# A change to a kernel

A Trainium2 kernel in raw Bass. Each change is traced through the code before it is run; then its result is given, and at the end why.

## The inputs

From the reference program:

~~~python
kernel_name = 'mk_conv_preact_d2_conv_nchw256_r4_2b1e96'
~~~

The reference program's inputs, by name, type and shape:

~~~text
x: float32 [32, 64, 56, 56]
L0_conv_dw_weight: float32 [64, 1, 3, 3]
L0_conv_prelu1_a: float32 [64]
L0_conv_bn1_gamma: float32 [64]
L0_conv_bn1_beta: float32 [64]
L0_conv_bn1_mean: float32 [64]
L0_conv_bn1_var: float32 [64]
L0_conv_pw_weight: float32 [64, 64]
L0_conv_prelu2_a: float32 [64]
L0_conv_bn2_gamma: float32 [64]
L0_conv_bn2_beta: float32 [64]
L0_conv_bn2_mean: float32 [64]
L0_conv_bn2_var: float32 [64]
L1_conv_W: float32 [576, 64]
L1_conv_b: float32 [576]
~~~

## The kernel

This version passes the check below. Parts that the changes do not touch are left out, as marked.

~~~python
from contextlib import ExitStack
import concourse.bass as bass
from concourse import mybir
F32 = mybir.dt.float32
BF16 = mybir.dt.bfloat16
FP16 = mybir.dt.float16
U32 = mybir.dt.uint32
ALU = mybir.AluOpType
ACT = mybir.ActivationFunctionType
AX = mybir.AxisListType
P = 128
RING = 4
X_RING = 3
EPS = 1e-5
def preact_involution_kernel(nc, x, dw, a1, gam1, bet1, mu1, var1, pw, a2, gam2, bet2, mu2, var2, W, b, out):
    B, C, H, WD = x.shape
    KK = 9
    NPIX = H * WD
    TILES = B * C // P
    ROWS = 7
    CH = ROWS * WD
    CHUNKS = H // ROWS
    QUARTERS = CHUNKS // 2
    QP = 2 * CH
    QR = 2 * ROWS
    HP, WP = H + 2, WD + 2
    UNITS = QUARTERS * KK
    SLOTS = 3
    JOBS = CHUNKS // 2
    N_GROUP = 2 * NPIX
    BUFS = 3
    PLANES = 9
    PAIR_K = KK - 1
# ... lines 34 to 36 left out
    with ExitStack() as ctx:
        def sb(name, shape, dt):
            return ctx.enter_context(nc.sbuf_tensor(name, shape, dt))
        def sem(name):
            return ctx.enter_context(nc.semaphore(name))
# ... lines 42 to 47 left out
        prod = sb("prod", [P, BUFS, PLANES, QP], F32)
# ... lines 49 to 62 left out
        ident_f32 = sb("ident_f32", [P, P], F32)
        w_t = sb("w_t", [P, KK, C], F32)
        bias = sb("bias", [P, KK], F32)
# ... lines 66 to 69 left out
        RAW = KK * C + C + 2 * KK
        raw = prod[:, 0, 0, 0:RAW]
        LARGE = KK * C + KK
# ... lines 73 to 75 left out
        tap_ps = ctx.enter_context(nc.psum_tensor("tap_ps", [P, SLOTS, 2, 512], F32))
        dw_ps = ctx.enter_context(nc.psum_tensor("dw_ps", [P, 2, 512], F32))
# ... lines 78 to 85 left out
        SUM1, SH1, NM1, SQ1, SHV1, VARIANCE1, RP1, QS, QB, B4, INV1, QS_ZS, MEAN1, CEN1, SUM0_B = range(14, 29)
# ... lines 87 to 90 left out
        def c_(n):
            return col[:, n:n + 1]
        def two(n):
            return col[:, n:n + 2]
        def p_(n):
            return prm[:, n:n + 1]
        signed_in, rows_in, w_in, prm_turned = sem("signed_in"), sem("rows_in"), sem("w_in"), sem("prm_turned")
        ident_ready, ident32_ready, pads_ready, half_ready = sem("ident_ready"), sem("ident32_ready"), sem("pads_ready"), sem("half_ready")
        rows_too, diag_ready = sem("rows_too"), sem("diag_ready")
        squared = sem("squared")
        x_first, sum0_half, signs_part = sem("x_first"), sem("sum0_half"), sem("signs_part")
        pool_set, dve_set, act_set = sem("pool_set"), sem("dve_set"), sem("act_set")
        var_eps_ready, rs_ready, signs_ready, signs_set = sem("var_eps_ready"), sem("rs_ready"), sem("signs_ready"), sem("signs_set")
        bias_ready, w_turned, pw_turned, k_ready, pwk_ready = sem("bias_ready"), sem("w_turned"), sem("pw_turned"), sem("k_ready"), sem("pwk_ready")
        consts_ready, w_copied = sem("consts_ready"), sem("w_copied")
        x_loaded = [sem(f"x_loaded{i}") for i in range(X_RING)]
        sum0_done, nm0_done, sq0_done, var0_done, r0_done = sem("sum0_done"), sem("nm0_done"), sem("sq0_done"), sem("var0_done"), sem("r0_done")
        signs_done, inv_z_done, ratio_done = sem("signs_done"), sem("inv_z_done"), sem("ratio_done")
        sum1_done, nm1_done, sq1_done, var1_done, r1_done = sem("sum1_done"), sem("nm1_done"), sem("sq1_done"), sem("var1_done"), sem("r1_done")
        shuffled = [sem(f"shuffled_{name}") for name in ("mean0", "var0", "mean1", "var1")]
        pow0_done, pow1_done, r0_step, r1_step = sem("pow0_done"), sem("pow1_done"), sem("r0_step"), sem("r1_step")
        last_summed, last_added = sem("last_summed"), sem("last_added")
        q_done, inverse_done, b4_done = sem("q_done"), sem("inverse_done"), sem("b4_done")
        mirrored = [sem("mirrored0"), sem("mirrored1")]
        dw_ready, ab_done, pw_ready, relu_done, h_ready, x1_done = (
            sem("dw_ready"), sem("ab_done"), sem("pw_ready"), sem("relu_done"), sem("h_ready"), sem("x1_done"))
        taps_ready, prod_done = sem("taps_ready"), sem("prod_done")
        summed67, summed_wide, summed35, summed = sem("summed67"), sem("summed_wide"), sem("summed35"), sem("summed")
        folded, paired = [sem(f"folded{i}") for i in range(BUFS)], sem("paired")
        mean_added = sem("mean_added")
        stored = [sem("stored0"), sem("stored1")]
        def wait(eng, s, value):
            if value > 0:
                eng.wait_ge(s, value)
        class Tile:
            def __init__(self, n):
                self.n, self.slot, self.x_slot, self.par = n, n % RING, n % X_RING, n % 2
                self.first, self.last = n == 0, n == TILES - 1
            def count(self, per, plus=0):
                return self.n * per + plus
            def rounds(self, per=16):
                return (self.n // X_RING + 1) * per
        def tiles(place, g, delay=0):
            for n in range(TILES):
                if UNITS * n + EARLY.get(n, {}).get(place, COURSE[place]) + delay == g:
                    yield Tile(n)
        def jobs(g, delay):
            for j in range(JOBS):
                for t in tiles(f"job{j}", g, delay):
                    yield t, j
        def quarters(g, delay):
            qq, rest = divmod(g - delay, KK)
            if not rest and 0 <= qq < TILES * QUARTERS:
                yield Tile(qq // QUARTERS), qq % QUARTERS
        def taps(g):
            if 0 <= g < TILES * UNITS:
                yield Tile(g // UNITS), g % UNITS
        units = range(-2 * UNITS - 4, TILES * UNITS + 2 * UNITS)
        def quarter(t, qq):
            return t.n * QUARTERS + qq
        def dve_sums(t):
            return t.n == 1
        def on_pool(g):
            return g % QUARTERS in POOLED and g < (TILES - 1) * QUARTERS
        def pooled(g):
            return sum(on_pool(n) for n in range(g + 1))
        def kept(g):
            return g + 1 - pooled(g)
        def planes(g):
            return [prod[:, g % BUFS, n, :] for n in range(PLANES)]
        def in_ring(t, j):
            return t.first and j % 2 == 1
        def dw_banks(t, j):
            return tap_ps[:, slots["dw", j][0], :, :] if in_ring(t, j) else dw_ps[:, :, :]
        def slots_in_turn():
            freed, holder, found = {}, [None] * SLOTS, {}
            for g in units:
                for t, j in jobs(g, AB_DELAY):
                    if in_ring(t, j):
                        freed["dw", j] = len(freed)
                for t, j in jobs(g, X1_DELAY):
                    freed["job", t.count(JOBS, j)] = len(freed)
                for t, u in taps(g):
                    if u % KK != PAIR_K or on_pool(g // KK):
                        freed["tap", g] = len(freed)
                for t, qq in quarters(g, KK):
                    if not on_pool(quarter(t, qq)):
                        freed["tap", KK * quarter(t, qq) + PAIR_K] = len(freed)
            for g in units:
                uses = [("dw", j) for t, j in jobs(g, 0) if in_ring(t, j)] + [("tap", g) for _ in taps(g)] + [("job", t.count(JOBS, j)) for t, j in jobs(g, PW_DELAY)]
                for use in uses:
                    slot = min(range(SLOTS), key=lambda s: freed.get(holder[s], -1))
                    found[use] = slot, holder[slot]
                    holder[slot] = use
            return found
        slots = slots_in_turn()
        def rows3(ap):
            return ap.rearrange("p (a b) -> p a b", b=WD)
        def once(place, g):
            return PROLOGUE[place] == g
        def row(eng, n, v, landed=rows_in):
            eng.dma_start(prm_rows[n:n + 1, :].rearrange("o (s c) -> o s c", s=2),
                          v.rearrange("(o c) -> o c", o=1).unsqueeze(1).broadcast_to([1, 2, C])).then_inc(landed, 16)
        block = ctx.enter_context(nc.Block())
        @block.sync
        def _(sp):
            row(sp, 4, var1)
            sp.dma_start(dw_raw, dw.rearrange("c a i j -> c (a i j)").unsqueeze(0).broadcast_to([2, C, KK])).then_inc(signed_in, 16)
            sp.dma_start(pw_raw, pw.unsqueeze(0).broadcast_to([2, C, C])).then_inc(signed_in, 16)
# ... lines 200 to 207 left out
            def store(t, qq):
                alone = t.last and qq >= 2
                if not alone and qq % 2 == 0:
                    return
                if t.last and qq == QUARTERS - 1:
                    sp.wait_ge(last_summed, 2)
                else:
                    sp.wait_ge(summed, quarter(t, qq) + 1)
                first = qq if alone else qq - 1
                sp.dma_start(out_t[t.n, :, first * QP:(qq + 1) * QP].rearrange("p (q n) -> p q n", n=QP),
                             ob[:, first:qq + 1, :]).then_inc(stored[qq // 2], 16)
            def mirror_half(t, half):
                wait(sp, q_done, t.count(2, half + 1))
                for side in range(2):
                    own, other = slice(side * C, side * C + C), slice(P - C - side * C, P - side * C)
                    of_quarters = q[other, t.par, 1:1 + H, :].rearrange("p (q s r) w -> p q s r w", s=2, r=ROWS)
                    sp.dma_start(mirror[own, t.par, 2 * half:2 * half + 2, :, :],
                                 of_quarters[:, 2 * half:2 * half + 2, side, :, :]).then_inc(mirrored[half], 16)
            def load(t):
                sp.wait_ge(q_done, t.count(2, 2 - 2 * X_RING))
                sp.dma_start(xb[:, t.x_slot, :], x_t[t.n]).then_inc(x_loaded[t.x_slot], 16)
            for g in units:
                for t, qq in quarters(g, OUT_DELAY + 1):
                    store(t, qq)
                for half in range(2):
                    for t in tiles(f"q{half}", g, 1):
                        if half == 0:
                            wait(sp, taps_ready, t.count(UNITS, -UNITS))
                        mirror_half(t, half)
                for t in tiles("load", g):
                    if t.n >= X_RING:
                        load(t)
            sp.wait_ge(stored[0], 16 * TILES)
            sp.wait_ge(stored[1], 16 * (TILES + 1))
        @block.gpsimd
        def _(pool):
            pool.memset(ident_f32[:], 0.0).then_inc(pool_set, 1)
            pool.memset(ident[:], 0.0).then_inc(pool_set, 1)
            pool.memset(minus_half[:], -0.5).then_inc(pool_set, 1)
# ... lines 247 to 257 left out
            def s_(t, n):
                return st[:, t.slot, n:n + 1]
            def rstd(t, shuf, own, other, var, var_done, power, pow_done):
                wait(pool, shuf, t.count(1, 1))
                pool.tensor_scalar(s_(t, var), s_(t, own), s_(t, other), EPS * N_GROUP, ALU.add, ALU.add).then_inc(var_done, 1)
                wait(pool, var_done, t.count(1, 1))
                pool.tensor_tensor(s_(t, power), s_(t, var), minus_half[:, 0:1], ALU.pow).then_inc(pow_done, 1)
            def rstd0(t):
                rstd(t, shuffled[1], SQ0, SHV0, VAR0, var0_done, RP0, pow0_done)
            def rstd1(t):
                rstd(t, shuffled[3], SQ1, SHV1, VARIANCE1, var1_done, RP1, pow1_done)
            def fold(t, qq):
                g = quarter(t, qq)
                wait(pool, prod_done, KK * g + 6)
                pool.dma_start(prod[:, g % BUFS, 3:6, :], prod[:, g % BUFS, 0:3, :], accum_op=ALU.add,
                               max_dma_last_dim=6 * QP).then_inc(folded[g % BUFS], 16)
            def add_early(t, qq):
                g = quarter(t, qq)
                pr = planes(g)
                if not on_pool(g):
                    pool.wait_ge(paired, kept(g))
                    pool.tensor_tensor(pr[6], pr[6], pr[7], ALU.add).then_inc(summed67, 1)
            def add_wide(t, qq):
                g = quarter(t, qq)
                pr = prod[:, g % BUFS, :, :]
                pool.wait_ge(folded[g % BUFS], 16 * (g // BUFS + 1))
                if on_pool(g):
                    pool.wait_ge(mean_added, pooled(g))
                    pool.tensor_tensor(pr[:, 3:6, :], pr[:, 3:6, :], pr[:, 6:9, :], ALU.add).then_inc(summed_wide, 1)
                else:
                    pool.wait_ge(summed67, kept(g))
                    pool.tensor_tensor(pr[:, 3:5, :], pr[:, 3:5, :], pr[:, 5:7, :], ALU.add).then_inc(summed_wide, 1)
            def add35(t, qq):
                g = quarter(t, qq)
                pr = planes(g)
                if on_pool(g):
                    pool.wait_ge(summed_wide, g + 1)
                    pool.tensor_tensor(pr[3], pr[3], pr[5], ALU.add).then_inc(summed35, 1)
            def final(t, qq):
                g = quarter(t, qq)
                pr = planes(g)
                wait(pool, stored[qq // 2], t.count(16))
                if on_pool(g):
                    pool.wait_ge(summed35, pooled(g))
                else:
                    pool.wait_ge(summed_wide, g + 1)
                pool.tensor_tensor(ob[:, qq, :], pr[3], pr[4], ALU.add).then_inc(summed, 1)
            for g in units:
                for what, delay in ((fold, FOLD_DELAY), (add_early, EARLY_ADD_DELAY), (add_wide, WIDE_ADD_DELAY),
                                    (add35, LATE_ADD_DELAY), (final, OUT_DELAY)):
                    for t, qq in quarters(g, delay):
                        if not (t.last and qq == QUARTERS - 1):
                            what(t, qq)
                for t in tiles("rstd0", g):
# ... lines 312 to 315 left out
        def _(pe):
            pe.wait_ge(ident32_ready, 1)
            pe.wait_ge(rows_in, 16 * 7)
            pe.wait_ge(rows_too, 16 * 3)
            pe.matmul(tap_ps[:, 0, 0, 0:10], prm_rows[:], ident_f32[0:10, 0:10], start=True, stop=True).then_inc(prm_turned, 1)
            pe.wait_ge(ident_ready, 1)
            pe.wait_ge(signs_ready, 3)
            pe.matmul(tap_ps[:, 2, 0, 0:P], pw_block[:], ident_bf[:], start=True, stop=True)
            pe.matmul(tap_ps[:, 2, 0, P:2 * P], pw_block[:], ident_sg[:], start=True, stop=True).then_inc(pw_turned, 1)
            def turn_w():
                pe.wait_ge(w_in, 16 * 2)
                pe.wait_ge(ab_done, JOBS)
                for k in range(KK):
                    for side in range(2):
                        own = slice(side * C, side * C + C)
                        last = pe.matmul(dw_ps[own, k // 8, (k % 8) * C:(k % 8) * C + C], w_raw[own, k * C:k * C + C],
                                         ident_f32[own, own], start=True, stop=True)
                last.then_inc(w_turned, 1)
            def wait_slot(kind, number):
                before = slots[kind, number][1]
                if before is None:
                    return
                was, n = before
                if was == "dw":
                    pe.wait_ge(ab_done, n + 1)
                elif was == "job":
                    pe.wait_ge(x1_done, n + 1)
                elif n % KK == PAIR_K and not on_pool(n // KK):
                    pe.wait_ge(paired, kept(n // KK))
                else:
                    pe.wait_ge(prod_done, n + 1)
            def unit(t, u):
                qq, k = divmod(u, KK)
                g = t.count(UNITS, u)
                slot = slots["tap", g][0]
                wait_slot("tap", g)
                if g == 0:
                    pe.wait_ge(w_copied, 1)
                for half in range(2):
                    if u == half * UNITS // 2:
                        pe.wait_ge(mirrored[half], t.count(32, 32))
                for out_side in range(2):
                    for side in range(2):
                        own, to = slice(side * C, side * C + C), slice(out_side * C, out_side * C + C)
                        first = (2 * qq + side) * ROWS + 1
                        moving = q[own, t.par, first:first + ROWS, 1:1 + WD] if side == out_side else mirror[own, t.par, qq, :, 1:1 + WD]
                        mm = pe.matmul(rows3(tap_ps[to, slot, side, 0:CH]), w_t[own, k, :], moving, start=True, stop=True)
                mm.then_inc(taps_ready, 1)
            def add_to_last(k):
                g = TILES * QUARTERS - 1
                pe.wait_ge(ab_done, TILES * JOBS)
                pe.wait_ge(prod_done, KK * g + k + 1)
                for half in range(2):
                    mm = pe.matmul(dw_ps[:, half, 0:CH], ident_f32[:], prod[:, g % BUFS, k, half * CH:half * CH + CH],
                                   start=(k == 0), stop=(k == PAIR_K - 3))
                if k == PAIR_K - 3:
                    mm.then_inc(last_added, 1)
            def depthwise(t, j, taps):
                if t.n < 2 and taps.start == 0:
                    pe.wait_ge(signs_part, j + 1 if t.first else 5 + j // 2)
                    if t.n == 1 and j == 0:
                        pe.wait_ge(w_copied, 1)
                elif j == 0 and taps.start == 0:
                    pe.wait_ge(signs_done, t.count(1, -1))
                banks = dw_banks(t, j)
                if taps.start == 0:
                    if in_ring(t, j):
                        wait_slot("dw", j)
                    else:
                        wait(pe, ab_done, j - 1 if t.first else t.count(JOBS, j))
                for k in taps:
                    dy, dx = divmod(k, 3)
                    for image in range(2):
                        own = slice(image * C, image * C + C)
                        for chunk in range(2):
                            to = slice(chunk * C, chunk * C + C)
                            first = (2 * j + chunk) * ROWS + dy
                            mm = pe.matmul(rows3(banks[to, image, 0:CH]), dw_diag[own, k, own],
                                           signs[own, t.par, first:first + ROWS, dx:dx + WD],
                                           start=(k == 0), stop=(k == KK - 1))
                if taps.stop == KK:
                    mm.then_inc(dw_ready, 1)
            def pointwise(t, j):
                slot = slots["job", t.count(JOBS, j)][0]
                if t.first and j == 0:
                    pe.wait_ge(pwk_ready, 1)
                    pe.matmul(tap_ps[:, 2, 1, 0:1], pw_k[:], minus_k_terms[:], start=True, stop=True).then_inc(k_ready, 1)
                    pe.wait_ge(consts_ready, 1)
                wait_slot("job", t.count(JOBS, j))
                pe.wait_ge(ab_done, t.count(JOBS, j + 1))
                for n, pw_n in enumerate((pw_a, pw_b)):
                    for chunk in range(2):
                        own = slice(chunk * C, chunk * C + C)
                        for image in range(2):
                            to = slice(image * C, image * C + C)
                            mm = pe.matmul(tap_ps[to, slot, chunk, 0:CH], pw_n[own, own], ab[own, j % 2, n, image, :],
                                           start=(n == 0), stop=(n == 1))
                mm.then_inc(pw_ready, 1)
            def add_h(t, j):
                slot = slots["job", t.count(JOBS, j)][0]
                pe.wait_ge(relu_done, t.count(JOBS, j + 1))
                for n, pw_n in enumerate((pw_a_sg, pw_b_sg)):
                    for chunk in range(2):
                        own = slice(chunk * C, chunk * C + C)
                        for image in range(2):
                            to = slice(image * C, image * C + C)
                            mm = pe.matmul(tap_ps[to, slot, chunk, 0:CH], pw_n[own, own], ab[own, j % 2, n, image, :],
                                           start=False, stop=(n == 1), skip_group_check=True)
                mm.then_inc(h_ready, 1)
            pe.wait_ge(diag_ready, 1)
            for g in units:
                if once("turn_w", g):
                    turn_w()
                for t, u in taps(g):
                    unit(t, u)
                    if t.last and u in ADD_TO_LAST:
                        for k in ADD_TO_LAST[u]:
                            add_to_last(k)
                for part in range(3):
                    for t, j in jobs(g, part):
                        depthwise(t, j, range(3 * part, 3 * part + 3))
                for t, j in jobs(g, PW_DELAY):
                    pointwise(t, j)
                for t, j in jobs(g, ADD_H_DELAY):
                    add_h(t, j)
        @block.scalar
        def _(act):
            def acts(o, i, f, **kw):
                return nc.scalar.activation(o, i, f, **kw)
            for n, v in ((9, var2), (5, a2), (1, gam1), (3, mu1), (2, bet1), (6, gam2)):
                row(nc.scalar, n, v)
            act.wait_ge(signed_in, 16 * 2)
            act.wait_ge(half_ready, 1)
# ... lines 449 to 451 left out
            def s_(t, n):
                return st[:, t.slot, n:n + 1]
            junk = [None]
            def junk_free(done, value):
                if junk[0]:
                    act.wait_ge(*junk[0])
                junk[0] = done, value
            def conv_act(t, j):
                act.wait_ge(dw_ready, t.count(JOBS, j + 1))
                wait(act, h_ready, t.count(JOBS, j - 1))
                if t.first and j == 0:
                    act.wait_ge(signs_set, 1)
                banks = dw_banks(t, j)
                acts(ab[:, j % 2, 0, :, :], banks[:, :, 0:CH], ACT.Sign, scale=c_(A_SC), bias=c_(A_BI))
                acts(ab[:, j % 2, 1, :, :], banks[:, :, 0:CH], ACT.Sign, scale=c_(B_SC), bias=c_(B_BI)).then_inc(ab_done, 1)
            def relu_act(t, j):
                slot = slots["job", t.count(JOBS, j)][0]
                act.wait_ge(pw_ready, t.count(JOBS, j + 1))
                bank = tap_ps[:, slot, :, 0:CH]
                acts(bank, bank, ACT.Relu, scale=c_(NEG_D), bias=c_(NEG_DK)).then_inc(relu_done, 1)
            def sum0_first(t):
                for part, ready in ((SUM0, x_first), (SUM0_B, x_loaded[0])):
                    half = slice(part // SUM0_B * NPIX // 2, (part // SUM0_B + 1) * NPIX // 2)
                    act.wait_ge(ready, 16)
                    acts(unused[:, half], xb[:, 0, half], ACT.Copy, scale=-1.0 / N_GROUP, accum_out=s_(t, part)).then_inc(sum0_half, 1)
                act.wait_ge(sum0_half, 2)
                acts(s_(t, SUM0), s_(t, SUM0), ACT.Identity, bias=s_(t, SUM0_B)).then_inc(sum0_done, 1)
                junk[0] = sum0_half, 2
            def sum0(t):
                if t.first:
                    sum0_first(t)
                    return
                act.wait_ge(x_loaded[t.x_slot], t.rounds())
                junk_free(sum0_done, t.count(1, 1))
                acts(unused[:], xb[:, t.x_slot, :], ACT.Copy, scale=-1.0 / N_GROUP, accum_out=s_(t, SUM0)).then_inc(sum0_done, 1)
            def square0(t):
                junk_free(sq0_done, t.count(1, 1))
                acts(unused[:], xb[:, t.x_slot, :], ACT.Square, bias=s_(t, NM0), accum_out=s_(t, SQ0)).then_inc(sq0_done, 1)
            def sum1(t):
                act.wait_ge(x1_done, t.count(JOBS, JOBS))
                wait(act, sum1_done, t.count(1, 0))
                acts(scaled[:], sums[:, t.par, :], ACT.Identity, scale=s_(t, NEG_ZS), bias=s_(t, HALF_B),
                     accum_out=s_(t, SUM1)).then_inc(sum1_done, 1)
            def square1(t):
                act.wait_ge(shuffled[2], t.count(1, 1))
                acts(s_(t, NM1), s_(t, SUM1), ACT.Identity, bias=s_(t, SH1)).then_inc(nm1_done, 1)
                act.wait_ge(nm1_done, t.count(2, 1))
                acts(s_(t, CEN1), s_(t, ZB), ACT.Identity, bias=s_(t, NM1)).then_inc(nm1_done, 1)
                act.wait_ge(nm1_done, t.count(2, 2))
                junk_free(sq1_done, t.count(1, 1))
                acts(unused[:], xb[:, t.x_slot, :], ACT.Square, scale=s_(t, ZS), bias=s_(t, CEN1), accum_out=s_(t, SQ1)).then_inc(sq1_done, 1)
            def signs_second(a, z):
                acts(signs[:, 1, 1 + a:1 + z, 1:1 + WD], rows3(xb[:, 1, :])[:, a:z, :], ACT.Sign,
                     bias=s_(Tile(1), NM0)).then_inc(signs_part, 1)
            def sign0(t):
                if not dve_sums(t):
                    act.wait_ge(shuffled[0], t.count(1, 1))
                    acts(s_(t, NM0), s_(t, SUM0), ACT.Identity, bias=s_(t, SH0)).then_inc(nm0_done, 1)
                act.wait_ge(nm0_done, t.count(1, 1))
                if t.n == 1:
                    signs_second(0, 30)
                    return
                wait(act, dw_ready, t.count(JOBS, -JOBS))
                if t.first:
                    act.wait_ge(pads_ready, 4)
                    for n, (a, z) in enumerate(((0, 16), (16, 30), (30, 44), (44, H))):
                        done = acts(signs[:, 0, 1 + a:1 + z, 1:1 + WD], rows3(xb[:, 0, :])[:, a:z, :], ACT.Sign,
                                    bias=s_(t, NM0)).then_inc(signs_part, 1)
                    return
                acts(signs[:, t.par, 1:1 + H, 1:1 + WD], rows3(xb[:, t.x_slot, :]), ACT.Sign, bias=s_(t, NM0)).then_inc(signs_done, 1)
            def scales0(t):
                act.wait_ge(pow0_done, t.count(1, 1))
                if t.first:
                    act.wait_ge(consts_ready, 1)
                acts(s_(t, R0), s_(t, RP0), ACT.Copy, scale=float(N_GROUP) ** 0.5)
                acts(s_(t, ZS), s_(t, RP0), ACT.Copy, scale=float(N_GROUP) ** 0.5, bias=1.0).then_inc(r0_step, 1)
                act.wait_ge(r0_step, t.count(1, 1))
                acts(s_(t, ZB), s_(t, NM0), ACT.Identity, scale=s_(t, R0), bias=c_(Z_BI))
                acts(s_(t, NEG_ZS), s_(t, ZS), ACT.Copy, scale=-1.0 / N_GROUP).then_inc(r0_done, 1)
                act.wait_ge(r0_done, t.count(1, 1))
                acts(s_(t, HALF_B), s_(t, ZB), ACT.Copy, scale=-0.5 / JOBS)
            def q_pass(t):
                if t.first:
                    act.wait_ge(pads_ready, 8)
                    act.wait_ge(bias_ready, 1)
                act.wait_ge(pow1_done, t.count(1, 1))
                acts(s_(t, QS), s_(t, RP1), ACT.Copy, scale=float(N_GROUP) ** 0.5).then_inc(r1_step, 1)
                acts(s_(t, MEAN1), s_(t, NM1), ACT.Copy, scale=-1.0)
                act.wait_ge(r1_step, t.count(1, 1))
                acts(s_(t, QS_ZS), s_(t, QS), ACT.Copy, scale=s_(t, ZS))
                acts(s_(t, QB), s_(t, CEN1), ACT.Copy, scale=s_(t, QS)).then_inc(r1_done, 1)
                act.wait_ge(r1_done, t.count(1, 1))
                wait(act, prod_done, t.count(UNITS, -UNITS))
            def q_half(t, half):
                a, z = half * H // 2, (half + 1) * H // 2
                acts(q[:, t.par, 1 + a:1 + z, 1:1 + WD], rows3(xb[:, t.x_slot, :])[:, a:z, :], ACT.Identity,
                     scale=s_(t, QS_ZS), bias=s_(t, QB)).then_inc(q_done, 1)
            def centre_bias(t):
                act.wait_ge(inverse_done, t.count(1, 1))
                acts(s_(t, B4), s_(t, INV1), ACT.Identity, bias=bias[:, 4:5]).then_inc(b4_done, 1)
            def add_mean(t, qq):
                g = quarter(t, qq)
                if on_pool(g):
                    act.wait_ge(prod_done, KK * (g + 1))
                    acts(prod[:, g % BUFS, 8, :], prod[:, g % BUFS, 8, :], ACT.Identity, bias=s_(t, MEAN1)).then_inc(mean_added, 1)
            for g in units:
                for t, qq in quarters(g, MEAN_DELAY):
                    add_mean(t, qq)
                for t, j in jobs(g, AB_DELAY):
                    conv_act(t, j)
                for t, j in jobs(g, RELU_DELAY):
                    relu_act(t, j)
                for place, what in (("sum0", sum0), ("sign0", sign0), ("square0", square0), ("scales0", scales0),
                                    ("sum1", sum1), ("square1", square1), ("q0", q_pass)):
                    for t in tiles(place, g):
                        if not (dve_sums(t) and what in (sum0, square0)):
                            what(t)
                for half in range(2):
                    for t in tiles(f"q{half}", g):
                        q_half(t, half)
                if once("signs_rest", g):
                    signs_second(30, H)
# ... lines 574 to 576 left out
        def _(dve):
            v = nc.vector
            steps = [0]
            def then(ins):
                steps[0] += 1
                ins.then_inc(dve_set, 1)
                dve.wait_ge(dve_set, steps[0])
            def s_(t, n):
                return st[:, t.slot, n:n + 1]
            PAIR = [i ^ 1 for i in range(32)]
            def shuffle(t, ready, own, other, shuf):
                wait(dve, ready, t.count(1, 1))
                v.stream_shuffle(s_(t, other), s_(t, own), PAIR).then_inc(shuf, 1)
            def mean0(t):
                shuffle(t, sum0_done, SUM0, SH0, shuffled[0])
            def sum0(t):
                dve.wait_ge(x_loaded[t.x_slot], t.rounds())
                v.tensor_scalar(centred, xb[:, t.x_slot, :], -1.0 / N_GROUP, None, ALU.mult, ALU.add,
                                accum_out=s_(t, SUM0)).then_inc(sum0_done, 1)
            def square_piece(t, n):
                piece = centred[:, n * QP:(n + 1) * QP]
                then(v.tensor_scalar(piece, xb[:, t.x_slot, n * QP:(n + 1) * QP], s_(t, NM0), None, ALU.add))
                v.scalar_tensor_tensor(piece, piece, 1.0, piece, ALU.mult, ALU.mult,
                                       accum_out=squares[:, n:n + 1]).then_inc(squared, 1)
            def square0(t):
                dve.wait_ge(squared, JOBS)
                v.tensor_scalar(scaled_squares[:], squares[:], 1.0, None, ALU.mult, ALU.add,
                                accum_out=s_(t, SQ0)).then_inc(sq0_done, 1)
            def nm0(t):
                dve.wait_ge(shuffled[0], t.count(1, 1))
                v.tensor_scalar(s_(t, NM0), s_(t, SUM0), s_(t, SH0), None, ALU.add).then_inc(nm0_done, 1)
                dve.wait_ge(nm0_done, t.count(1, 1))
            def var0(t):
                shuffle(t, sq0_done, SQ0, SHV0, shuffled[1])
            def mean1(t):
                shuffle(t, sum1_done, SUM1, SH1, shuffled[2])
            def var1(t):
                shuffle(t, sq1_done, SQ1, SHV1, shuffled[3])
# ... lines 615 to 673 left out
            def copy_w():
                dve.wait_ge(w_turned, 1)
                v.tensor_copy(w_t[:, 0:8, :].rearrange("p k c -> p (k c)"), dw_ps[:, 0, :])
                v.tensor_copy(w_t[:, 8, :], dw_ps[:, 1, 0:C]).then_inc(w_copied, 1)
            def inv_z(t):
                dve.wait_ge(r0_step, t.count(1, 1))
                v.reciprocal(s_(t, INVZ), s_(t, ZS)).then_inc(inv_z_done, 1)
            def ratio(t):
                dve.wait_ge(inv_z_done, t.count(1, 1))
                v.tensor_scalar(s_(t, RATIO), s_(t, INVZ), c_(S2_SG), None, ALU.mult).then_inc(ratio_done, 1)
            def x1_sum(t, j):
                if j == 0:
                    dve.wait_ge(ratio_done, t.count(1, 1))
                dve.wait_ge(h_ready, t.count(JOBS, j + 1))
                xj = xb[:, t.x_slot, j * QP:(j + 1) * QP].rearrange("p (a n) -> p a n", a=2)
                slot = slots["job", t.count(JOBS, j)][0]
                v.scalar_tensor_tensor(xj, tap_ps[:, slot, :, 0:CH], s_(t, RATIO), xj, ALU.mult, ALU.add,
                                       accum_out=sums[:, t.par, j:j + 1]).then_inc(x1_done, 1)
            def centre_bias(t):
                wait(dve, r1_step, t.count(1, 1))
                v.reciprocal(s_(t, INV1), s_(t, QS)).then_inc(inverse_done, 1)
            def product(t, u):
                qq, k = divmod(u, KK)
                dy, dx = divmod(k, 3)
                if u == 0:
                    dve.wait_ge(q_done, t.count(2, 2))
                if u == 4:
                    dve.wait_ge(b4_done, t.count(1, 1))
                g = quarter(t, qq)
                if k == 0:
                    wait(dve, folded[g % BUFS], 16 * (g // BUFS))
                if k == 3:
                    wait(dve, summed, g - BUFS + 1)
                dve.wait_ge(taps_ready, t.count(UNITS, u + 1))
                r = qq * QR + dy
                psum = tap_ps[:, slots["tap", t.count(UNITS, u)][0], :, 0:CH]
                place = psum if k == PAIR_K and not on_pool(g) else prod[:, g % BUFS, k, :].rearrange("p (j n) -> p j n", j=2)
                v.scalar_tensor_tensor(
                    place.rearrange("p j (a b) -> p j a b", b=WD),
                    psum.rearrange("p j (a b) -> p j a b", b=WD),
                    s_(t, B4) if k == 4 else bias[:, k:k + 1],
                    q[:, t.par, r:r + QR, dx:dx + WD].rearrange("p (j a) b -> p j a b", j=2),
                    ALU.add, ALU.mult).then_inc(prod_done, 1)
            def pair(t, qq):
                g = quarter(t, qq)
                if on_pool(g):
                    return
                dve.wait_ge(prod_done, KK * (g + 1))
                into = prod[:, g % BUFS, 7, :].rearrange("p (j n) -> p j n", j=2)
                v.scalar_tensor_tensor(into, tap_ps[:, slots["tap", KK * g + PAIR_K][0], :, 0:CH], s_(t, MEAN1), into,
                                       ALU.add, ALU.add).then_inc(paired, 1)
            def last_quarter(t):
                ob_n, g = QUARTERS - 1, quarter(t, QUARTERS - 1)
                two_banks = dw_ps[:, :, 0:CH]
                six, seven = (prod[:, g % BUFS, k, :].rearrange("p (j n) -> p j n", j=2) for k in (6, 7))
                dve.wait_ge(last_added, 1)
                v.scalar_tensor_tensor(two_banks, two_banks, 0.0, six, ALU.add, ALU.add).then_inc(last_summed, 1)
                dve.wait_ge(last_summed, 1)
                dve.wait_ge(paired, kept(g))
                dve.wait_ge(stored[1], t.count(16))
                v.scalar_tensor_tensor(ob[:, ob_n, :].rearrange("p (j n) -> p j n", j=2), two_banks, 0.0, seven,
                                       ALU.add, ALU.add).then_inc(last_summed, 1)
            for g in units:
                if once("bias", g):
                    dve.wait_ge(w_in, 16 * 2)
                    v.tensor_copy(bias[:], b_raw).then_inc(bias_ready, 1)
                if once("copy_w", g):
                    copy_w()
# ... lines 742 to 760 left out
COURSE = {
# ... lines 762 to 784 left out
EARLY = {
# ... lines 786 to 806 left out
 1: {'sum0': -100,
# ... lines 808 to 815 left out
     'job0': -37,
     'job1': -29,
     'job2': -24,
     'job3': -18,
     'sum1': -10,
     'mean1': -10,
# ... lines 822 to 825 left out
     'q1': -7,
     'inverse': -5},
 2: {'sum0': -60,
     'mean0': -59,
     'sign0': -58,
     'square0': -53,
     'var0': -49,
     'rstd0': -51,
     'scales0': -46,
     'inv_z': -46,
     'ratio': -45,
     'job0': -42,
     'job1': -37,
     'job2': -31,
     'job3': -25},
}
PROLOGUE = {
    'bias': -49,
 'turn_w': -43,
 'copy_w': -45,
 'signs_rest': -43,
 'square_0': -57,
 'square_1': -53,
 'square_2': -52,
 'square_3': -47,
}
AB_DELAY = 2
RELU_DELAY = 6
ADD_TO_LAST = {30: (0,), 31: (1,), 32: (2,), 35: (3, 4, 5)}
PW_DELAY = 6
ADD_H_DELAY = 7
X1_DELAY = 8
FOLD_DELAY = 4
EARLY_ADD_DELAY = 14
MEAN_DELAY = 12
WIDE_ADD_DELAY = 20
LATE_ADD_DELAY = 22
POOLED = 1, 2, 3
OUT_DELAY = 25
_INS = ["x", "L0_conv_dw_weight", "L0_conv_prelu1_a", "L0_conv_bn1_gamma", "L0_conv_bn1_beta", "L0_conv_bn1_mean",
        "L0_conv_bn1_var", "L0_conv_pw_weight", "L0_conv_prelu2_a", "L0_conv_bn2_gamma", "L0_conv_bn2_beta",
        "L0_conv_bn2_mean", "L0_conv_bn2_var", "L1_conv_W", "L1_conv_b"]
def kernel(**inputs):
    import numpy as _np
    import concourse.bacc as _bacc
    from concourse import mybir as _mybir
    from concourse.bass_utils import run_bass_kernel_spmd as _run
    nc = _bacc.Bacc("TRN2", target_bir_lowering=False, num_devices=1)
    arrays, args = {}, []
    for name in _INS:
        a = _np.ascontiguousarray(inputs[name])
        arrays[f"in_{name}_dram"] = a
        args.append(nc.dram_tensor(f"in_{name}_dram", a.shape, _mybir.dt.from_np(a.dtype), kind="ExternalInput").ap())
    shape = inputs["x"].shape
    args.append(nc.dram_tensor("out_0_dram", shape, _mybir.dt.from_np(_np.dtype("float32")), kind="ExternalOutput").ap())
    preact_involution_kernel(nc, *args)
    r = _run(nc, [arrays], core_ids=[0])
    return r.results[0]["out_0_dram"]
~~~

## The check

Each version is built for the chip and then run in the instruction-level simulator with its race detector on. The run must end, and the outputs must be finite and agree with the reference within bounds. A version can fail by a data race, a semaphore race, a deadlock, NaN or inf, wrong values, a read of memory that it has not written, or a refusal by the build. The simulator fills memory that was never written with NaN and refuses most reads of bytes that still belong to an earlier tile. The race detector takes semaphore waits and drains, with what follows from them, as order. Queue order serves between TensorE's matmuls and transposes, except in the row-tile case below; on another engine it does not order a compute instruction's write after an earlier compute instruction's read, whatever the distance. It also counts as data races, when nothing orders them, two engines on one PSUM bank and 32-partition quadrant, reads included; two matmuls from different row tiles of one tiling mode into one bank and quadrant; and two Pool instructions in which different Q7 cores both read or both write the same 16 partitions, the cores being counted from each operand's start partition. A wait on an engine's compute instruction covers its earlier compute instructions. Most reads of SBUF or PSUM bytes last written under another tensor's name are refused, padding included.

## Change 1, to the kernel above

~~~diff
--- before.py
+++ after.py
@@ -117,7 +117,7 @@
         taps_ready, prod_done = sem("taps_ready"), sem("prod_done")
         summed67, summed_wide, summed35, summed = sem("summed67"), sem("summed_wide"), sem("summed35"), sem("summed")
         folded, paired = [sem(f"folded{i}") for i in range(BUFS)], sem("paired")
-        mean_added = sem("mean_added")
+        mean_added, banks_added = sem("mean_added"), sem("banks_added")
         stored = [sem("stored0"), sem("stored1")]
         def wait(eng, s, value):
             if value > 0:
@@ -152,10 +152,18 @@
             return t.n == 1
         def on_pool(g):
             return g % QUARTERS in POOLED and g < (TILES - 1) * QUARTERS
+        def in_banks(g):
+            return g % QUARTERS in (SUMMED if g < (TILES - 1) * QUARTERS else SUMMED_LAST)
+        def is_kept(g):
+            return not on_pool(g) and not in_banks(g)
         def pooled(g):
             return sum(on_pool(n) for n in range(g + 1))
+        def banked(g):
+            return sum(in_banks(n) for n in range(g + 1))
         def kept(g):
-            return g + 1 - pooled(g)
+            return sum(is_kept(n) for n in range(g + 1))
+        def with_mean(g):
+            return pooled(g) + banked(g)
         def planes(g):
             return [prod[:, g % BUFS, n, :] for n in range(PLANES)]
         def in_ring(t, j):
@@ -171,10 +179,10 @@
                 for t, j in jobs(g, X1_DELAY):
                     freed["job", t.count(JOBS, j)] = len(freed)
                 for t, u in taps(g):
-                    if u % KK != PAIR_K or on_pool(g // KK):
+                    if u % KK != PAIR_K or not is_kept(g // KK):
                         freed["tap", g] = len(freed)
                 for t, qq in quarters(g, KK):
-                    if not on_pool(quarter(t, qq)):
+                    if is_kept(quarter(t, qq)):
                         freed["tap", KK * quarter(t, qq) + PAIR_K] = len(freed)
             for g in units:
                 uses = [("dw", j) for t, j in jobs(g, 0) if in_ring(t, j)] + [("tap", g) for _ in taps(g)] + [("job", t.count(JOBS, j)) for t, j in jobs(g, PW_DELAY)]
@@ -184,6 +192,11 @@
                     holder[slot] = use
             return found
         slots = slots_in_turn()
+        def convolved(g):
+            return sum(1 for n in range(-2 * UNITS, KK * g + PAIR_K) for _ in jobs(n, 0))
+        def banks_with_mean(g):
+            used = [n for n in range(TILES * QUARTERS) if in_banks(n) and KK * n + BANK_DELAY <= g]
+            return with_mean(used[-1]) if used else 0
         def rows3(ap):
             return ap.rearrange("p (a b) -> p a b", b=WD)
         def once(place, g):
@@ -274,7 +287,7 @@
             def add_early(t, qq):
                 g = quarter(t, qq)
                 pr = planes(g)
-                if not on_pool(g):
+                if is_kept(g):
                     pool.wait_ge(paired, kept(g))
                     pool.tensor_tensor(pr[6], pr[6], pr[7], ALU.add).then_inc(summed67, 1)
             def add_wide(t, qq):
@@ -282,10 +295,13 @@
                 pr = prod[:, g % BUFS, :, :]
                 pool.wait_ge(folded[g % BUFS], 16 * (g // BUFS + 1))
                 if on_pool(g):
-                    pool.wait_ge(mean_added, pooled(g))
+                    pool.wait_ge(mean_added, with_mean(g))
                     pool.tensor_tensor(pr[:, 3:6, :], pr[:, 3:6, :], pr[:, 6:9, :], ALU.add).then_inc(summed_wide, 1)
                 else:
-                    pool.wait_ge(summed67, kept(g))
+                    if in_banks(g):
+                        pool.wait_ge(mean_added, with_mean(g))
+                    else:
+                        pool.wait_ge(summed67, kept(g))
                     pool.tensor_tensor(pr[:, 3:5, :], pr[:, 3:5, :], pr[:, 5:7, :], ALU.add).then_inc(summed_wide, 1)
             def add35(t, qq):
                 g = quarter(t, qq)
@@ -340,7 +356,7 @@
                     pe.wait_ge(ab_done, n + 1)
                 elif was == "job":
                     pe.wait_ge(x1_done, n + 1)
-                elif n % KK == PAIR_K and not on_pool(n // KK):
+                elif n % KK == PAIR_K and is_kept(n // KK):
                     pe.wait_ge(paired, kept(n // KK))
                 else:
                     pe.wait_ge(prod_done, n + 1)
@@ -361,16 +377,25 @@
                         moving = q[own, t.par, first:first + ROWS, 1:1 + WD] if side == out_side else mirror[own, t.par, qq, :, 1:1 + WD]
                         mm = pe.matmul(rows3(tap_ps[to, slot, side, 0:CH]), w_t[own, k, :], moving, start=True, stop=True)
                 mm.then_inc(taps_ready, 1)
+            def add_in_banks(t, qq, k):
+                g = quarter(t, qq)
+                pe.wait_ge(prod_done, KK * (g + 1))
+                for half in range(2):
+                    mm = pe.matmul(dw_ps[:, half, 0:CH], ident_f32[:], prod[:, g % BUFS, k, half * CH:half * CH + CH],
+                                   start=False, stop=(k == 6), skip_group_check=True)
+                if k == 6:
+                    mm.then_inc(banks_added, 1)
             def add_to_last(k):
                 g = TILES * QUARTERS - 1
                 pe.wait_ge(ab_done, TILES * JOBS)
+                wait(pe, mean_added, with_mean(g))
                 pe.wait_ge(prod_done, KK * g + k + 1)
                 for half in range(2):
                     mm = pe.matmul(dw_ps[:, half, 0:CH], ident_f32[:], prod[:, g % BUFS, k, half * CH:half * CH + CH],
                                    start=(k == 0), stop=(k == PAIR_K - 3))
                 if k == PAIR_K - 3:
                     mm.then_inc(last_added, 1)
-            def depthwise(t, j, taps):
+            def depthwise(t, j, taps, g):
                 if t.n < 2 and taps.start == 0:
                     pe.wait_ge(signs_part, j + 1 if t.first else 5 + j // 2)
                     if t.n == 1 and j == 0:
@@ -383,6 +408,7 @@
                         wait_slot("dw", j)
                     else:
                         wait(pe, ab_done, j - 1 if t.first else t.count(JOBS, j))
+                        wait(pe, mean_added, banks_with_mean(g))
                 for k in taps:
                     dy, dx = divmod(k, 3)
                     for image in range(2):
@@ -431,9 +457,13 @@
                     if t.last and u in ADD_TO_LAST:
                         for k in ADD_TO_LAST[u]:
                             add_to_last(k)
+                for k, delay in ((7, BANK_DELAY), (6, BANK_DELAY + 1)):
+                    for t, qq in quarters(g, delay):
+                        if in_banks(quarter(t, qq)):
+                            add_in_banks(t, qq, k)
                 for part in range(3):
                     for t, j in jobs(g, part):
-                        depthwise(t, j, range(3 * part, 3 * part + 3))
+                        depthwise(t, j, range(3 * part, 3 * part + 3), g)
                 for t, j in jobs(g, PW_DELAY):
                     pointwise(t, j)
                 for t, j in jobs(g, ADD_H_DELAY):
@@ -554,9 +584,17 @@
                 if on_pool(g):
                     act.wait_ge(prod_done, KK * (g + 1))
                     acts(prod[:, g % BUFS, 8, :], prod[:, g % BUFS, 8, :], ACT.Identity, bias=s_(t, MEAN1)).then_inc(mean_added, 1)
+            def take_from_banks(t, qq):
+                g = quarter(t, qq)
+                if in_banks(g):
+                    act.wait_ge(banks_added, banked(g))
+                    acts(prod[:, g % BUFS, 6, :].rearrange("p (j n) -> p j n", j=2), dw_ps[:, :, 0:CH], ACT.Identity,
+                         bias=s_(t, MEAN1)).then_inc(mean_added, 1)
             for g in units:
                 for t, qq in quarters(g, MEAN_DELAY):
                     add_mean(t, qq)
+                for t, qq in quarters(g, TAKE_DELAY):
+                    take_from_banks(t, qq)
                 for t, j in jobs(g, AB_DELAY):
                     conv_act(t, j)
                 for t, j in jobs(g, RELU_DELAY):
@@ -707,7 +745,13 @@
                 dve.wait_ge(taps_ready, t.count(UNITS, u + 1))
                 r = qq * QR + dy
                 psum = tap_ps[:, slots["tap", t.count(UNITS, u)][0], :, 0:CH]
-                place = psum if k == PAIR_K and not on_pool(g) else prod[:, g % BUFS, k, :].rearrange("p (j n) -> p j n", j=2)
+                place = prod[:, g % BUFS, k, :].rearrange("p (j n) -> p j n", j=2)
+                if k == PAIR_K and is_kept(g):
+                    place = psum
+                elif k == PAIR_K and in_banks(g):
+                    dve.wait_ge(ab_done, convolved(g))
+                    wait(dve, mean_added, with_mean(g) - 1)
+                    place = dw_ps[:, :, 0:CH]
                 v.scalar_tensor_tensor(
                     place.rearrange("p j (a b) -> p j a b", b=WD),
                     psum.rearrange("p j (a b) -> p j a b", b=WD),
@@ -716,7 +760,7 @@
                     ALU.add, ALU.mult).then_inc(prod_done, 1)
             def pair(t, qq):
                 g = quarter(t, qq)
-                if on_pool(g):
+                if not is_kept(g):
                     return
                 dve.wait_ge(prod_done, KK * (g + 1))
                 into = prod[:, g % BUFS, 7, :].rearrange("p (j n) -> p j n", j=2)
@@ -835,9 +879,9 @@
      'inv_z': -46,
      'ratio': -45,
      'job0': -42,
-     'job1': -37,
-     'job2': -31,
-     'job3': -25},
+     'job1': -32,
+     'job2': -29,
+     'job3': -24},
 }
 PROLOGUE = {
     'bias': -49,
@@ -860,7 +904,11 @@
 MEAN_DELAY = 12
 WIDE_ADD_DELAY = 20
 LATE_ADD_DELAY = 22
-POOLED = 1, 2, 3
+POOLED = 0, 1, 2
+SUMMED = 3,
+SUMMED_LAST = 0, 1
+BANK_DELAY = 12
+TAKE_DELAY = 14
 OUT_DELAY = 25
 _INS = ["x", "L0_conv_dw_weight", "L0_conv_prelu1_a", "L0_conv_bn1_gamma", "L0_conv_bn1_beta", "L0_conv_bn1_mean",
         "L0_conv_bn1_var", "L0_conv_pw_weight", "L0_conv_prelu2_a", "L0_conv_bn2_gamma", "L0_conv_bn2_beta",
~~~

### Trace

1. Hunks in order.
 - New semaphore `banks_added`.
 - New `in_banks`, `is_kept`, `banked`, `with_mean`; `kept` is redefined.
 - `slots_in_turn` frees tap 8 early unless kept.
 - New `convolved`, `banks_with_mean`.
 - Pool: `add_early` only for kept quarters; `add_wide` waits `mean_added` or `summed67`.
 - PE: `wait_slot` condition; new `add_in_banks` into `dw_ps`; `add_to_last` and `depthwise` get `mean_added` waits; the adds are issued at delays 12 and 13.
 - ACT: `take_from_banks` reads `dw_ps` and writes plane 6.
 - DVE: product k=8 goes to `tap_ps`, `dw_ps` or plane 8; `pair` only for kept.
 - Tile 2 jobs move to -32, -29, -24. POOLED becomes 0,1,2; SUMMED 3; SUMMED_LAST 0,1.

2. Constants. `C` = 64 follows from the two 64-row sides. JOBS = 4 gives QUARTERS = 4, UNITS = 36, H = 56, and CH = 392 at WD = 56 fits a 512-column bank. The printed shapes give `TILES` = 32*64/128 = 16; tile 3 is taken as the last in samples. The COURSE and `EARLY[0]` job places are left out.

3. Arithmetic of a bank quarter. Plane 8's product lands in `dw_ps`; PE adds 7, then 6; ACT adds MEAN1 and stores into plane 6. Pool does 3:5 += 5:7, so 3+=5 and 4+=6, then `final` adds 3+4. The fold brought 0..2 into 3..5. All nine products and one mean are in the sum. Pooled quarters still use 6:9 and `add35`, as before.

4. Do `start=False` matmuls add to what DVE wrote? The Trainium skill's PSUM page says VectorE writes leave the written bits alone, and that a matmul without the first flag adds where the bit is set. Before g=3, `depthwise` for tile 2 job 0 ran with `start=(k == 0)` on each bank and each 64-partition half, then set columns 0:392 in all four quadrants. `turn_w` fills only 64 columns of bank 1, but it precedes the tile 1 jobs, which set the bits again. In the last tile no start intervenes before `add_to_last`. The bits are set for every bank quarter.

5. First bank quarter, g=3 (taps 27..35). Tile 1 jobs start at 36-37=-1, 7, 12, 18; tile 2 at 72-42=30, 40, 43, 48. `convolved(3)` counts starts below 35: 4+4+1=9. DVE waits `ab_done` 9, so ACT has read job 0 of tile 2, and the PE writes precede that through `dw_ready`. `convolved` begins at -72 while `units` begins at -76; tile 0's places are unseen, so whether a start falls in -76..-73 is open. `turn_w` at -43 needs all four, which does not settle it.

6. PE at 39 waits `prod_done` 36, adds plane 7; at 40 adds plane 6 and increments `banks_added`. In the same unit, later in program order, job 1's depthwise waits `banks_with_mean(40)`: 27+12=39≤40, so `with_mean(3)`=3+1=4. ACT's take increments `mean_added` to 4 after reading both banks. A job starting at 35..38 would get no such wait, and one at 39 would block the PE before its own plane 6 add. The old place of job 1, 72-37=35, fell exactly there; the edit moves it to 40. Tile 3 onward rests on the unseen COURSE.

7. Can PE's stop at unit 40 lock up? The take is at ACT unit 41, ahead of the rest of unit 41. ACT work up to 40 needs at most the PE's unit-40 tap and job 0's `pointwise` at 36 and `add_h` at 37, all issued earlier. DVE products up to 40 need taps up to 40, issued before the depthwise. No cycle appears in the printed lines.

8. `mean_added` counts. ACT increments in order: 12, 21, 30 for g=0..2, 41 for g=3, 48 for g=4. `with_mean` gives 1,2,3,4,5. All increments are from one engine in one order, so no semaphore race. `add_wide` for g=3 at 47 waits 4. DVE's product of g=3 waits 3, from unit 30.

9. Last tile, g=12,13 with four tiles: product at tile unit 8 waits `with_mean(12)-1`=9+4-1=12, thus the take of g=11. Adds at 12 and 13, take at 14. g=13 writes at 17 after waiting 13; take at 23. `add_to_last` at unit 30 waits `with_mean(15)`=14 and all `ab_done`, so its start is ordered behind the ACT read.

10. Is kept-count use consistent? With four tiles only g=14,15 are kept: `paired` 1 and 2. `wait_slot` for tap 8 of g=14 waits `paired` 1; `add_early` makes `summed67` 1 and `add_wide` waits 1. `last_quarter` waits 2.

11. Ring reuse of `prod`. For g+3, k=3 onward waits `summed` ≥ g+1. That follows `summed_wide`, `mean_added`, `banks_added` and hence both PE reads of planes 7 and 6. ACT's overwrite of plane 6 waits `banks_added`, so it follows PE's read of that plane. Plane 8 is not read in a bank quarter, so stale data there is harmless. The fold touches 0..5 only.

12. Tap slots. Tap 8 of a bank quarter is released by `prod_done` in both `freed` and `wait_slot`. Moved tile 2 jobs hold slots 46-48, 49-51, 54-56, with no overlap. `conv_act` for job 2 at 45 needs `h_ready` 9 (unit 37); job 3 at 50 needs 10 (unit 47). Depthwise parts 40..42, 43..45, 48..50 do not interleave.

13. Tile 2 job 3 moves one unit later: x1 at 56 instead of 55. `sum1` and `mean1` of tile 2 come from COURSE, unseen. If `mean1` stood on DVE before unit 56 the engines would lock; the lines are left out.

14. Operands. DVE takes one PSUM input (`tap_ps`) and `q` from SBUF, writing fp32 to PSUM: legal. ACT reads PSUM and writes SBUF. Pool touches no PSUM. The full-array matmuls reach `dw_ps` only after `ab_done` through `prod_done`, and the next 64-row depthwise waits `mean_added`, so row tiles are semaphore-ordered. MEAN1 is written before `r1_done`, which ACT waits; slot 0 is reused only at tile 4.

15. Weighing. No fault is met in the printed lines. The riskiest access is DVE's product into `dw_ps` beside depthwise jobs, closed by `dve.wait_ge(ab_done, convolved(g))` and `wait(pe, mean_added, banks_with_mean(g))`. What remains is a COURSE job in the unguarded window, or an early `sum1`/`mean1`. The forecast is a pass.

Verdict before the run: it passes the check (chance of passing: 75 in 100).

### Result

The version passed the check.

## Why change 1 passed

A near version failed with a data race:

~~~text
PsumBankConflict: PSUM bank conflict (core 0): DVE WRITE(dw_ps) and the earlier PE WRITE(dw_ps) both use PSUM bank 6, partitions 0-31, and nothing orders them: the earlier instruction is PE instruction #627 and engine DVE is only synchronized with PE instructions through #618.
Prior Instruction I-1721 :  PE Matmult out=[dt.float32@dw_ps_set:[[1024, 64], [1, 392]]] in=[dt.bfloat16@signs_set+814:[[6728, 64], [58, 7], [1, 56]], dt.bfloat16@dw_diag_set+256:[[1152, 64], [1, 64]]] start_tensor_calc=False stop_tensor_calc=False tile_size=(64, 64) tile_position=(0, 0) 
[cut]
~~~

From that version to this one:

~~~diff
--- before.py
+++ after.py
@@ -880,7 +880,7 @@
      'ratio': -45,
      'job0': -42,
-     'job1': -37,
-     'job2': -31,
-     'job3': -25},
+     'job1': -32,
+     'job2': -29,
+     'job3': -24},
 }
 PROLOGUE = {
~~~

The exposed place is `dw_ps`, which a bank quarter now shares with the depthwise jobs. DVE writes g=3's ninth product there at unit 35 after `dve.wait_ge(ab_done, convolved(g))`, which covers only jobs that start before unit 35: 4+4+1=9. PE gets its guard from `wait(pe, mean_added, banks_with_mean(g))`, which is zero until unit 27+12=39. A job starting at 35 to 38 is therefore in neither count.

The near version had `'job1': -37`, so tile 2's job 1 started at 72-37=35. Its matmul and DVE's write had nothing between them. The message fits: `signs_set+814` is 14*58+2, row 14 and column 2, and `dw_diag_set+256` is tap 2, so this is job 1, chunk 0, in parity 0. Tile 2 is likely, as the message does not name it.

With `'job1': -32` the job starts at 40. The plane 6 add is issued first, then the depthwise waits for `mean_added` to reach 4, after ACT has read the banks. The other two jobs start at 43 and 48, behind that wait. The rule is the checker's: two engines on one PSUM bank and quadrant need an order. The Trainium skill's PSUM page says that such an overlap is a hardware error.

The trace in hindsight. The forecast was right. Step 6 decided it: it names the window 35..38, places the old job 1 in it at 72-37=35, and finds the new start 40 guarded by `mean_added` 4. Steps 5, 6 and 13 left open the unseen tile 0 places, the COURSE jobs from tile 3 on, and tile 2's `sum1` and `mean1`; step 9's figures took four tiles as a sample. The pass settles for this build that no COURSE job falls into an unguarded window unordered and that the later x1 at 56 locks nothing.

To carry over. When a PSUM buffer gets a second user guarded by counts computed from a schedule, list each job's start against both counts and look for a start that neither covers, here the units from the DVE write up to the PE add.
